# Tail reduction moved into the final accumulator, earlier evacuation of the squared sums, and a new placement of the second-layer tiles

A Trainium2 kernel in raw Bass, reviewed for correctness before it was run.

## The reference

~~~python
import numpy as np
import jax
import jax.numpy as jnp
def _softmax(x, axis=-1):
    return jax.nn.softmax(x, axis=axis)
def _gelu(x):
    return jax.nn.gelu(x, approximate=True)
def _silu(x):
    return jax.nn.silu(x)
def _sigmoid(x):
    return jax.nn.sigmoid(x)
def _layernorm(x, axis=-1, eps=1e-05):
    m = jnp.mean(x, axis=axis, keepdims=True)
    v = jnp.var(x, axis=axis, keepdims=True)
    return (x - m) / jnp.sqrt(v + eps)
def _scatter_add(tgt, idx, src, axis=0):
    return tgt.at[idx].add(src)
def _segment_sum(src, seg, n):
    return jax.ops.segment_sum(src, seg, n)
kernel_name = 'mk_rec_standalone_d1_rec_r8_9e02f9'
def setup_inputs(seed: int=0):
    np.random.seed(seed)
    _w = jnp.asarray
    def _rec_inputs():
        import jax
        import jax.numpy as jnp
        _rk = jax.random.key(seed)
        r_input_data = jax.random.uniform(jax.random.fold_in(_rk, 1), (512, 12500), jnp.float32, 0.0, 1)
        return r_input_data
    r_input_data = _rec_inputs()
    def _L0_rec_setup():
        import jax, jax.numpy as jnp
        import numpy as np
        B, N_DIMS, EMBED_DIM = (1024, 12500, 16)
        H1, H2 = (128, 64)
        def _xavier(key, shape):
            fan_in, fan_out = (shape[-1], shape[-2] if len(shape) > 1 else shape[-1])
            lim = jnp.sqrt(6.0 / (fan_in + fan_out)).astype(jnp.float32)
            return jax.random.uniform(key, shape, jnp.float32, -lim, lim)
        key = jax.random.key(seed)
        ks = jax.random.split(key, 9)
        input_data = jax.random.uniform(ks[0], (B, N_DIMS), jnp.float32)
        W_lin = _xavier(ks[1], (1, N_DIMS))
        b_lin = jnp.zeros((1,), jnp.float32)
        factors = _xavier(ks[2], (N_DIMS, EMBED_DIM))
        W1 = _xavier(ks[3], (H1, EMBED_DIM))
        b1 = jnp.zeros((H1,), jnp.float32)
        W2 = _xavier(ks[4], (H2, H1))
        b2 = jnp.zeros((H2,), jnp.float32)
        W3 = _xavier(ks[5], (1, H2))
        b3 = jnp.zeros((1,), jnp.float32)
        return {'input_data': input_data, 'W_lin': W_lin, 'b_lin': b_lin, 'factors': factors, 'W1': W1, 'b1': b1, 'W2': W2, 'b2': b2, 'W3': W3, 'b3': b3}
    _L0_rec_all = _L0_rec_setup()
    _L0_rec_in = {k: v for k, v in _L0_rec_all.items() if k in ('W_lin', 'b_lin', 'factors', 'W1', 'b1', 'W2', 'b2', 'W3', 'b3')}
    del _L0_rec_all
    return {'r_input_data': r_input_data, 'L0_rec_W_lin': _L0_rec_in['W_lin'], 'L0_rec_b_lin': _L0_rec_in['b_lin'], 'L0_rec_factors': _L0_rec_in['factors'], 'L0_rec_W1': _L0_rec_in['W1'], 'L0_rec_b1': _L0_rec_in['b1'], 'L0_rec_W2': _L0_rec_in['W2'], 'L0_rec_b2': _L0_rec_in['b2'], 'L0_rec_W3': _L0_rec_in['W3'], 'L0_rec_b3': _L0_rec_in['b3']}
def reference(r_input_data, L0_rec_W_lin, L0_rec_b_lin, L0_rec_factors, L0_rec_W1, L0_rec_b1, L0_rec_W2, L0_rec_b2, L0_rec_W3, L0_rec_b3):
    import jax
    import jax.numpy as jnp
    def _L0_rec_ref(input_data, W_lin, b_lin, factors, W1, b1, W2, b2, W3, b3):
        import jax, jax.numpy as jnp
        import numpy as np
        B, N_DIMS, EMBED_DIM = (1024, 12500, 16)
        H1, H2 = (128, 64)
        def _xavier(key, shape):
            fan_in, fan_out = (shape[-1], shape[-2] if len(shape) > 1 else shape[-1])
            lim = jnp.sqrt(6.0 / (fan_in + fan_out)).astype(jnp.float32)
            return jax.random.uniform(key, shape, jnp.float32, -lim, lim)
        x_reg = input_data @ W_lin.T + b_lin
        emb = input_data @ factors
        sum_squared = jnp.square(emb.sum(axis=1))
        squared_sum = (jnp.square(input_data) @ jnp.square(factors)).sum(axis=1)
        h = jax.nn.relu(emb @ W1.T + b1)
        h = jax.nn.relu(h @ W2.T + b2)
        dnn_out = h @ W3.T + b3
        x = x_reg + 0.5 * (sum_squared - squared_sum)[:, None] + dnn_out
        x = 0.5 + jax.nn.sigmoid(x) * 5.0
        return x.squeeze()
    y = _L0_rec_ref(r_input_data, L0_rec_W_lin, L0_rec_b_lin, L0_rec_factors, L0_rec_W1, L0_rec_b1, L0_rec_W2, L0_rec_b2, L0_rec_W3, L0_rec_b3)
    return y
_drawn_inputs = setup_inputs
def setup_inputs(seed=0):
    import zlib
    import numpy as np
    out = dict(_drawn_inputs(seed))
    spreads = {'L0_rec_b1': (0.0, 0.8), 'L0_rec_b2': (0.0, 2.0)}
    factors = {'L0_rec_W2': 4.205,
     'r_input_data': 3.761,
     'L0_rec_W_lin': 8.0,
     'L0_rec_factors': 4.932,
     'L0_rec_W1': 7.117}
    for name, (base, spread) in spreads.items():
        noise = np.random.default_rng([zlib.crc32(name.encode()), seed]).standard_normal(out[name].shape)
        drawn = base * np.exp(spread * noise) if base else spread * noise
        out[name] = jnp.asarray(drawn.astype(out[name].dtype))
    for name, factor in factors.items():
        out[name] = (out[name] * factor).astype(out[name].dtype)
    return out
~~~

## The kernel before

This version passed the check below.

~~~python
from contextlib import ExitStack
import concourse.bass as bass
from concourse import mybir
F32 = mybir.dt.float32
BF16 = mybir.dt.bfloat16
ALU = mybir.AluOpType
ACT = mybir.ActivationFunctionType
AX_X = mybir.AxisListType.X
P = 128
B = 512
D = 12500
E = 16
H1, H2 = 128, 64
QUAD = 32
TILES = P // QUAD
HALF = B // 2
BLOCK = B // TILES
CHUNKS = -(-D // P)
LAST_ROWS = D - (CHUNKS - 1) * P
W = E + 1
GROUP = TILES
RING = 4
SLOTS = 2
LAPS = 5
GROUPS = LAPS * RING
LOOPED = GROUPS * GROUP
TAIL = (4, 4, 4, 2, 2, 1, 1)
SINGLE = TAIL.index(1)
TAIL_CHUNKS = CHUNKS - LOOPED
assert sum(TAIL) == TAIL_CHUNKS and TAIL[-1] == 1
C_W1 = 0
C_W2 = C_W1 + H1
C_W3 = C_W2 + H2
C_B1 = C_W3 + 2
C_B2 = C_B1 + 1
C_BIAS = C_B2 + 1
C_LIN = C_BIAS + 1
C_FAC = C_LIN + 1
C_SQ = C_FAC + 1
C_HALF = C_SQ + 1
C_TAIL = C_HALF + TILES
C_ALL = C_TAIL + TAIL_CHUNKS * W
def build(nc, w_loop, x_loop, x_tail, x_end, params, out):
    with ExitStack() as ctx:
        def sb(name, shape, dt=F32):
            return ctx.enter_context(nc.sbuf_tensor(name, shape, dt))
        def psum(name, shape):
            return ctx.enter_context(nc.psum_tensor(name, shape, F32))
        def sem(name):
            return ctx.enter_context(nc.semaphore(name))
        x = sb("x", [P, RING, GROUP * B])
        sq = sb("sq", [P, SLOTS, GROUP * B])
        xt = sb("xt", [P, TAIL_CHUNKS * B])
        sqt = sb("sqt", [P, TAIL_CHUNKS * B])
        w_all = sb("w_all", [P, LOOPED, W])
        fsq = sb("fsq", [P, LOOPED, E])
        g_all = sb("g_all", [P, LOOPED])
        fsqt = sb("fsqt", [P, TAIL_CHUNKS, E])
        gt = sb("gt", [P, TAIL_CHUNKS])
        w = sb("w", [P, SLOTS, GROUP * W])
        g = sb("g", [P, SLOTS, GROUP])
        par = sb("par", [P, C_ALL])
        zeros = sb("zeros", [P, B], BF16)
        warm = sb("warm", [P, 1])
        emb_sb = sb("emb_sb", [P, B])
        sqs_sb = sb("sqs_sb", [P, B])
        h1_sb = sb("h1_sb", [P, B])
        h2_sb = sb("h2_sb", [P, HALF])
        ones = sb("ones", [P, BLOCK])
        s2 = sb("s2", [P, BLOCK])
        sig = sb("sig", [P, BLOCK])
        y = sb("y", [P, BLOCK])
        emb = psum("emb", [P, B])
        sqs = psum("sqs", [P, B])
        h1 = [psum(f"h1_{q}", [P, B]) for q in range(TILES)]
        sums = psum("sums", [P, B])
        fin = psum("fin", [P, B])
        w_loaded = sem("w_loaded")
        loaded = [sem(f"loaded{r}") for r in range(RING)]
        tail_loaded = [sem(f"tail_loaded{t}") for t in range(len(TAIL))]
        par_loaded = sem("par_loaded")
        groups_used = sem("groups_used")
        w_ready = sem("w_ready")
        act_squared = sem("act_squared")
        dve_squared = sem("dve_squared")
        fsq_done = sem("fsq_done")
        g_done = sem("g_done")
        emb_done = sem("emb_done")
        sqs_done = sem("sqs_done")
        emb_copied = sem("emb_copied")
        sqs_copied = sem("sqs_copied")
        h1_done = sem("h1_done")
        h1_relu = [sem(f"h1_relu{q}") for q in range(TILES)]
        h2_done = sem("h2_done")
        h2_relu = sem("h2_relu")
        ones_set = sem("ones_set")
        sums_done = sem("sums_done")
        s2_done = sem("s2_done")
        fin_done = sem("fin_done")
        sig_done = sem("sig_done")
        y_done = sem("y_done")
        stored = sem("stored")
        tail = [(t, sum(TAIL[:t]), n, P if t < len(TAIL) - 1 else LAST_ROWS) for t, n in enumerate(TAIL)]
        def h1_of(q):
            return h1[q][:, 0:BLOCK], h1_sb[:, q * BLOCK:(q + 1) * BLOCK]
        def h2_of(q):
            rows = slice(q // 2 * H2, (q // 2 + 1) * H2)
            bank = (emb, h1[0])[q % 2]
            return bank[rows, 0:BLOCK], h2_sb[rows, q % 2 * BLOCK:(q % 2 + 1) * BLOCK]
        b1 = par[:, C_B1:C_B1 + 1]
        def b2(q):
            return par[q // 2 * H2:(q // 2 + 1) * H2, C_B2:C_B2 + 1]
        block = ctx.enter_context(nc.Block())
        @block.sync
        def _(sp):
            sp.dma_start(w_all[:, :, :], w_loop).then_inc(w_loaded, 16)
            for r in range(RING):
                sp.dma_start(x[:, r, :], x_loop[r]).then_inc(loaded[r], 16)
            sp.dma_start(par[:, :], params).then_inc(par_loaded, 16)
            with sp.Fori(1, LAPS) as lap:
                for r in range(RING):
                    sp.wait_ge(groups_used, SLOTS + (lap - 1) * RING + r + 1)
                    sp.dma_start(x[:, r, :], x_loop[bass.ds(lap * RING + r, 1)]).then_inc(loaded[r], 16)
            for t, c, n, rows in tail:
                src = x_end if t == len(TAIL) - 1 else x_tail[:, c * B:(c + n) * B]
                sp.dma_start(xt[0:rows, c * B:(c + n) * B], src).then_inc(tail_loaded[t], 16)
            sp.wait_ge(y_done, 1)
            sp.dma_start(out.rearrange("(q b) -> q b", b=BLOCK), y[::QUAD, :]).then_inc(stored, 16)
            sp.wait_ge(stored, 16)
        @block.gpsimd
        def _(pool):
            nc.gpsimd.memset(zeros[:, :], 0.0).then_inc(groups_used, SLOTS)
            nc.gpsimd.memset(ones[:, :], 1.0).then_inc(ones_set, 1)
            pool.wait_ge(w_loaded, 16)
            pool.wait_ge(g_done, 1)
            with pool.Fori(0, LAPS) as lap:
                for r in range(RING):
                    n = lap * RING + r
                    pool.wait_ge(groups_used, n + 1)
                    nc.gpsimd.tensor_copy(w[:, r % SLOTS, :].rearrange("p (c k) -> p c k", k=W),
                                          w_all[:, bass.ds(n * GROUP, GROUP), :])
                    nc.gpsimd.tensor_copy(g[:, r % SLOTS, :],
                                          g_all[:, bass.ds(n * GROUP, GROUP)]).then_inc(w_ready, 1)
        @block.scalar
        def _(act):
            nc.scalar.activation(warm[:, :], nc.const_aps.tensor(0.0, (P, 1), F32), ACT.Sigmoid)
            with act.Fori(0, LAPS) as lap:
                for r in range(RING):
                    n = lap * RING + r
                    act.wait_ge(loaded[r], (lap + 1) * 16)
                    act.wait_ge(groups_used, n + 1)
                    nc.scalar.activation(sq[:, r % SLOTS, 0:GROUP * B // 2], x[:, r, 0:GROUP * B // 2],
                                         ACT.Square).then_inc(act_squared, 1)
            for t, c, n, rows in tail:
                act.wait_ge(tail_loaded[t], 16)
                half = slice(c * B, c * B + n * HALF)
                nc.scalar.activation(sqt[0:rows, half], xt[0:rows, half], ACT.Square).then_inc(act_squared, 1)
            act.wait_ge(emb_done, 1)
            for q in range(TILES):
                cols = slice(q * BLOCK, (q + 1) * BLOCK)
                nc.scalar.copy(emb_sb[:, cols], emb[:, cols]).then_inc(emb_copied, 1)
            act.wait_ge(par_loaded, 16)
            for q in range(1, TILES, 2):
                act.wait_ge(h1_done, q + 1)
                src, dst = h1_of(q)
                nc.scalar.activation(dst, src, ACT.Relu, bias=b1).then_inc(h1_relu[q], 1)
            act.wait_ge(sums_done, 1)
            nc.scalar.activation(s2[:, :], sums[:, 0:BLOCK], ACT.Square).then_inc(s2_done, 1)
            for q in range(1, TILES, 2):
                act.wait_ge(h2_done, q + 1)
                src, dst = h2_of(q)
                nc.scalar.activation(dst, src, ACT.Relu, bias=b2(q)).then_inc(h2_relu, 1)
            act.wait_ge(fin_done, 1)
            nc.scalar.activation(sig[:, :], fin[:, 0:BLOCK], ACT.Sigmoid).then_inc(sig_done, 1)
        @block.vector
        def _(dve):
            def square(dst, src, done):
                nc.vector.tensor_tensor(dst, src, src, ALU.mult).then_inc(done, 1)
            def factor_sums(fsq_, g_, f, count):
                nc.vector.scalar_tensor_tensor(out=fsq_, in0=f, scalar=-0.5, in1=f,
                                               op0=ALU.mult, op1=ALU.mult).then_inc(fsq_done, 1)
                dve.wait_ge(fsq_done, count)
                nc.vector.tensor_reduce(g_, fsq_, AX_X, ALU.add).then_inc(g_done, 1)
            dve.wait_ge(w_loaded, 16)
            factor_sums(fsq[:, :, :], g_all[:, :], w_all[:, :, 0:E], 1)
            with dve.Fori(0, LAPS) as lap:
                for r in range(RING):
                    n = lap * RING + r
                    dve.wait_ge(loaded[r], (lap + 1) * 16)
                    dve.wait_ge(groups_used, n + 1)
                    square(sq[:, r % SLOTS, GROUP * B // 2:], x[:, r, GROUP * B // 2:], dve_squared)
            dve.wait_ge(par_loaded, 16)
            w_tail = par[:, C_TAIL:C_ALL].rearrange("p (c k) -> p c k", k=W)
            factor_sums(fsqt[:, :, :], gt[:, :], w_tail[:, :, 0:E], 2)
            for t, c, n, rows in tail:
                dve.wait_ge(tail_loaded[t], 16)
                half = slice(c * B + n * HALF, (c + n) * B)
                square(sqt[0:rows, half], xt[0:rows, half], dve_squared)
            dve.wait_ge(sqs_done, 1)
            nc.vector.tensor_copy(sqs_sb[:, :], sqs[:, :]).then_inc(sqs_copied, 1)
            def relu(tiles, b, done):
                src, dst = tiles
                nc.vector.tensor_scalar(dst, src, b, 0.0, ALU.add, ALU.max).then_inc(done, 1)
            for q in range(0, TILES, 2):
                dve.wait_ge(h1_done, q + 1)
                relu(h1_of(q), b1, h1_relu[q])
            for q in range(0, TILES, 2):
                dve.wait_ge(h2_done, q + 1)
                relu(h2_of(q), b2(q), h2_relu)
            dve.wait_ge(sig_done, 1)
            nc.vector.tensor_scalar(y[:, :], sig[:, :], 5.0, 0.5, ALU.mult, ALU.add).then_inc(y_done, 1)
        @block.tensor
        def _(pe):
            def add(acc, weights, data):
                return nc.tensor.matmul(acc, weights, data, start=False, stop=True, skip_group_check=True)
            pe.wait_ge(groups_used, SLOTS)
            for acc in (emb, sqs):
                for q in range(TILES):
                    nc.tensor.matmul(acc[QUAD * q:QUAD * (q + 1), :], zeros[:, 0:QUAD], zeros[:, :],
                                     start=True, stop=True)
            for acc in (sums, fin):
                nc.tensor.matmul(acc[:, 0:BLOCK], zeros[:, 0:P], zeros[:, 0:BLOCK], start=True, stop=True)
            def products(acc, weights, width, data, n, rows=P):
                pieces = TILES // n
                step = B // pieces
                for c in range(n):
                    for k in range(pieces):
                        q = QUAD * (c * pieces + k)
                        last = add(acc[q:q + width, k * step:(k + 1) * step],
                                   weights[0:rows, c * width:(c + 1) * width],
                                   data[0:rows, c * B + k * step:c * B + (k + 1) * step])
                return last
            with pe.Fori(0, LAPS) as lap:
                for r in range(RING):
                    n = lap * RING + r
                    pe.wait_ge(w_ready, n + 1)
                    pe.wait_ge(loaded[r], (lap + 1) * 16)
                    products(emb, w[:, r % SLOTS, :], W, x[:, r, :], GROUP)
                    pe.wait_ge(act_squared, n + 1)
                    pe.wait_ge(dve_squared, n + 1)
                    products(sqs, g[:, r % SLOTS, :], 1, sq[:, r % SLOTS, :], GROUP).then_inc(groups_used, 1)
            def row_product(acc, column, data):
                for q in range(TILES):
                    last = add(acc[QUAD * q:QUAD * q + 1, 0:BLOCK], column(q), data(q))
                return last
            def par_column(c):
                return par[:, c:c + 1]
            def block_of(t):
                return lambda q: t[:, q * BLOCK:(q + 1) * BLOCK]
            def tail_products(t):
                _, c, n, rows = tail[t]
                pe.wait_ge(tail_loaded[t], 16)
                return products(emb, par[:, C_TAIL + c * W:C_TAIL + (c + n) * W], W, xt[:, c * B:(c + n) * B], n, rows)
            def tail_square_products(t):
                _, c, n, rows = tail[t]
                pe.wait_ge(act_squared, GROUPS + t + 1)
                pe.wait_ge(dve_squared, GROUPS + t + 1)
                if n > 1:
                    return products(sqs, gt[:, c:c + n], 1, sqt[:, c * B:(c + n) * B], n, rows)
                return row_product(fin, lambda q: gt[0:rows, c:c + 1],
                                   lambda q: sqt[0:rows, c * B + q * BLOCK:c * B + (q + 1) * BLOCK])
            pe.wait_ge(par_loaded, 16)
            pe.wait_ge(g_done, 2)
            pe.wait_ge(ones_set, 1)
            row_product(fin, lambda q: par_column(C_BIAS), lambda q: ones[:, :])
            for t in range(SINGLE):
                tail_products(t)
                last = tail_square_products(t)
            last.then_inc(sqs_done, 1)
            for t in range(SINGLE, len(TAIL)):
                last = tail_products(t)
            last.then_inc(emb_done, 1)
            for t in range(SINGLE, len(TAIL)):
                tail_square_products(t)
            for q in range(TILES):
                pe.wait_ge(emb_copied, q + 1)
                nc.tensor.matmul(h1_of(q)[0], par[:, C_W1:C_W1 + H1], emb_sb[:, q * BLOCK:(q + 1) * BLOCK],
                                 start=True, stop=True).then_inc(h1_done, 1)
            row_product(sums, lambda q: par_column(C_FAC), block_of(emb_sb)).then_inc(sums_done, 1)
            for q in range(TILES):
                pe.wait_ge(h1_relu[q], 1)
                nc.tensor.matmul(h2_of(q)[0], par[:, C_W2:C_W2 + H2], h1_of(q)[1],
                                 start=True, stop=True).then_inc(h2_done, 1)
            row_product(fin, lambda q: par_column(C_LIN), block_of(emb_sb))
            pe.wait_ge(sqs_copied, 1)
            row_product(fin, lambda q: par_column(C_SQ), block_of(sqs_sb))
            pe.wait_ge(s2_done, 1)
            row_product(fin, lambda q: par_column(C_HALF + q), lambda q: s2[:, :])
            pe.wait_ge(h2_relu, TILES)
            row_product(fin, lambda q: par_column(C_W3 + q // 2),
                        lambda q: h2_sb[:, q % 2 * BLOCK:(q % 2 + 1) * BLOCK]).then_inc(fin_done, 1)
def kernel(r_input_data, L0_rec_W_lin, L0_rec_b_lin, L0_rec_factors, L0_rec_W1, L0_rec_b1,
           L0_rec_W2, L0_rec_b2, L0_rec_W3, L0_rec_b3):
    import numpy as np
    import concourse.bacc as bacc
    from concourse.bass_utils import run_bass_kernel_spmd
    xt = np.asarray(r_input_data).T
    full = (CHUNKS - 1) * P
    x_loop = np.ascontiguousarray(
        xt[:LOOPED * P].reshape(GROUPS, GROUP, P, B).transpose(0, 2, 1, 3).reshape(GROUPS, P, GROUP * B))
    x_tail = np.ascontiguousarray(
        xt[LOOPED * P:full].reshape(TAIL_CHUNKS - 1, P, B).transpose(1, 0, 2).reshape(P, -1))
    x_end = np.ascontiguousarray(xt[full:])
    weights = np.zeros((CHUNKS * P, W), np.float32)
    weights[:D, 0:E] = np.asarray(L0_rec_factors)
    weights[:D, E] = np.asarray(L0_rec_W_lin)[0]
    weights = weights.reshape(CHUNKS, P, W).transpose(1, 0, 2)
    w_loop = np.ascontiguousarray(weights[:, :LOOPED])
    params = np.zeros((P, C_ALL), np.float32)
    for q in range(0, P, QUAD):
        params[q:q + E, C_W1:C_W1 + H1] = np.asarray(L0_rec_W1).T
        params[q + E, C_LIN] = 1
        params[q:q + E, C_FAC] = 1
        params[q, C_SQ] = 1
        params[q, C_HALF + q // QUAD] = 0.5
    params[:, C_W2:C_W2 + H2] = np.asarray(L0_rec_W2).T
    params[:, C_B1] = np.asarray(L0_rec_b1)
    for h in range(2):
        params[h * H2:(h + 1) * H2, C_W3 + h] = np.asarray(L0_rec_W3)[0]
        params[h * H2:(h + 1) * H2, C_B2] = np.asarray(L0_rec_b2)
    params[0, C_BIAS] = np.asarray(L0_rec_b_lin)[0]
    params[1, C_BIAS] = np.asarray(L0_rec_b3)[0]
    params[:, C_TAIL:] = weights[:, LOOPED:].reshape(P, -1)
    nc = bacc.Bacc("TRN2", target_bir_lowering=False, num_devices=1)
    arrays = {"w_loop": w_loop, "x_loop": x_loop, "x_tail": x_tail, "x_end": x_end, "params": params}
    args = [nc.dram_tensor(name, a.shape, F32, kind="ExternalInput").ap() for name, a in arrays.items()]
    args.append(nc.dram_tensor("out", (B,), F32, kind="ExternalOutput").ap())
    build(nc, *args)
    return run_bass_kernel_spmd(nc, [arrays], core_ids=[0]).results[0]["out"]
~~~

## The change

The change shortens the serial end of the kernel. Only the four-chunk tail groups still add to `sqs`, so VectorE can copy that bank out and TensorE can fold it into `fin` while the last short tail groups are still arriving. The square products of the short groups go straight into `fin`, and the last `emb` product is still issued before the last square products. The second-layer tiles are placed so that consecutive tiles use opposite partition halves of one bank, and `b2`, `h2_sb` and the W3 columns follow that placement.

~~~diff
--- before.py
+++ after.py
@@ -24,9 +24,9 @@
 LAPS = 5
 GROUPS = LAPS * RING
 LOOPED = GROUPS * GROUP
 TAIL = (4, 4, 4, 2, 2, 1, 1)
-SINGLE = TAIL.index(1)
+SHORT = TAIL.index(2)
 TAIL_CHUNKS = CHUNKS - LOOPED
 assert sum(TAIL) == TAIL_CHUNKS and TAIL[-1] == 1
 C_W1 = 0
 C_W2 = C_W1 + H1
@@ -103,14 +103,14 @@
         tail = [(t, sum(TAIL[:t]), n, P if t < len(TAIL) - 1 else LAST_ROWS) for t, n in enumerate(TAIL)]
         def h1_of(q):
             return h1[q][:, 0:BLOCK], h1_sb[:, q * BLOCK:(q + 1) * BLOCK]
         def h2_of(q):
-            rows = slice(q // 2 * H2, (q // 2 + 1) * H2)
-            bank = (emb, h1[0])[q % 2]
-            return bank[rows, 0:BLOCK], h2_sb[rows, q % 2 * BLOCK:(q % 2 + 1) * BLOCK]
+            rows = slice(q % 2 * H2, (q % 2 + 1) * H2)
+            bank = (emb, h1[0])[q // 2]
+            return bank[rows, 0:BLOCK], h2_sb[rows, q // 2 * BLOCK:(q // 2 + 1) * BLOCK]
         b1 = par[:, C_B1:C_B1 + 1]
         def b2(q):
-            return par[q // 2 * H2:(q // 2 + 1) * H2, C_B2:C_B2 + 1]
+            return par[q % 2 * H2:(q % 2 + 1) * H2, C_B2:C_B2 + 1]
         block = ctx.enter_context(nc.Block())
         @block.sync
         def _(sp):
             sp.dma_start(w_all[:, :, :], w_loop).then_inc(w_loaded, 16)
@@ -195,10 +195,11 @@
             for t, c, n, rows in tail:
                 dve.wait_ge(tail_loaded[t], 16)
                 half = slice(c * B + n * HALF, (c + n) * B)
                 square(sqt[0:rows, half], xt[0:rows, half], dve_squared)
-            dve.wait_ge(sqs_done, 1)
-            nc.vector.tensor_copy(sqs_sb[:, :], sqs[:, :]).then_inc(sqs_copied, 1)
+                if t == SHORT:
+                    dve.wait_ge(sqs_done, 1)
+                    nc.vector.tensor_copy(sqs_sb[:, :], sqs[:, :]).then_inc(sqs_copied, 1)
             def relu(tiles, b, done):
                 src, dst = tiles
                 nc.vector.tensor_scalar(dst, src, b, 0.0, ALU.add, ALU.max).then_inc(done, 1)
             for q in range(0, TILES, 2):
@@ -254,25 +255,32 @@
             def tail_square_products(t):
                 _, c, n, rows = tail[t]
                 pe.wait_ge(act_squared, GROUPS + t + 1)
                 pe.wait_ge(dve_squared, GROUPS + t + 1)
-                if n > 1:
+                if t < SHORT:
                     return products(sqs, gt[:, c:c + n], 1, sqt[:, c * B:(c + n) * B], n, rows)
-                return row_product(fin, lambda q: gt[0:rows, c:c + 1],
-                                   lambda q: sqt[0:rows, c * B + q * BLOCK:c * B + (q + 1) * BLOCK])
+                for k in range(c, c + n):
+                    last = row_product(fin, lambda q: gt[0:rows, k:k + 1],
+                                       lambda q: sqt[0:rows, k * B + q * BLOCK:k * B + (q + 1) * BLOCK])
+                return last
             pe.wait_ge(par_loaded, 16)
             pe.wait_ge(g_done, 2)
             pe.wait_ge(ones_set, 1)
             row_product(fin, lambda q: par_column(C_BIAS), lambda q: ones[:, :])
-            for t in range(SINGLE):
+            for t in range(SHORT):
                 tail_products(t)
                 last = tail_square_products(t)
             last.then_inc(sqs_done, 1)
-            for t in range(SINGLE, len(TAIL)):
-                last = tail_products(t)
-            last.then_inc(emb_done, 1)
-            for t in range(SINGLE, len(TAIL)):
-                tail_square_products(t)
+            for t in range(SHORT, len(TAIL) - 1):
+                tail_products(t)
+                if t == SHORT + 1:
+                    pe.wait_ge(sqs_copied, 1)
+                    row_product(fin, lambda q: par_column(C_SQ), block_of(sqs_sb))
+                if t < len(TAIL) - 2:
+                    tail_square_products(t)
+            tail_products(len(TAIL) - 1).then_inc(emb_done, 1)
+            tail_square_products(len(TAIL) - 2)
+            tail_square_products(len(TAIL) - 1)
             for q in range(TILES):
                 pe.wait_ge(emb_copied, q + 1)
                 nc.tensor.matmul(h1_of(q)[0], par[:, C_W1:C_W1 + H1], emb_sb[:, q * BLOCK:(q + 1) * BLOCK],
                                  start=True, stop=True).then_inc(h1_done, 1)
@@ -281,15 +289,13 @@
                 pe.wait_ge(h1_relu[q], 1)
                 nc.tensor.matmul(h2_of(q)[0], par[:, C_W2:C_W2 + H2], h1_of(q)[1],
                                  start=True, stop=True).then_inc(h2_done, 1)
             row_product(fin, lambda q: par_column(C_LIN), block_of(emb_sb))
-            pe.wait_ge(sqs_copied, 1)
-            row_product(fin, lambda q: par_column(C_SQ), block_of(sqs_sb))
             pe.wait_ge(s2_done, 1)
             row_product(fin, lambda q: par_column(C_HALF + q), lambda q: s2[:, :])
             pe.wait_ge(h2_relu, TILES)
-            row_product(fin, lambda q: par_column(C_W3 + q // 2),
-                        lambda q: h2_sb[:, q % 2 * BLOCK:(q % 2 + 1) * BLOCK]).then_inc(fin_done, 1)
+            row_product(fin, lambda q: par_column(C_W3 + q % 2),
+                        lambda q: h2_sb[:, q // 2 * BLOCK:(q // 2 + 1) * BLOCK]).then_inc(fin_done, 1)
 def kernel(r_input_data, L0_rec_W_lin, L0_rec_b_lin, L0_rec_factors, L0_rec_W1, L0_rec_b1,
            L0_rec_W2, L0_rec_b2, L0_rec_W3, L0_rec_b3):
     import numpy as np
     import concourse.bacc as bacc
~~~

## The check

The check is the build for the chip, then a run in the instruction-level simulator with its race detector on. The run must end, and the outputs must be finite and agree with the reference within bounds. The ways it can end:

A. it passes
B. a data race: two accesses to the same memory (SBUF, PSUM or DRAM) that nothing orders, a PSUM bank conflict among them
C. a semaphore race: a wait that different increments can meet, or an increment or clear that is not ordered with a wait and can change what the wait sees
D. deadlock or hang: instructions wait on each other for ever, whether the build finds the cycle, the simulator stops, or the run times out
E. NaN or inf turns up in an output or on the way
F. wrong values: finite, but they differ from the reference by more than the check allows
G. a read of memory that was never written or still holds another tile's data, or an access out of bounds
H. the build refuses the kernel: no space, an operand or instruction that the hardware rules do not allow, or a check of the builder such as low-precision accumulation
I. the chip stops the program with an error

## The review, before the run

**Tail indices.** CHUNKS is 98, LOOPED is 80 and TAIL_CHUNKS is 18. `SHORT = TAIL.index(2)` is 3, so groups 0–2 (n=4) feed `sqs` and groups 3–6 (n=2,2,1,1) feed `fin`. TensorE runs `tail_products` for 0–2, then 3, 4, 5, then 6. It runs `tail_square_products` for 0–2, 3, 4, then 5, 6. Every group appears once in each list. No use of `SINGLE` remains.

**Short square products.** For n=2, ScalarE squares chunk c and VectorE chunk c+1. Both counters are awaited at `GROUPS + t + 1` before either is read. `row_product` evaluates its lambdas at once, so capturing `k` is harmless. `gt[0:rows, k:k+1]` and `sqt[0:rows, k * B + q * BLOCK:...]` name the same chunk; the last one uses 84 rows, all written. `g_done` ≥ 2 covers `gt`.

**`sqs` evacuation.** `last.then_inc(sqs_done, 1)` sits on the last matmul that ever writes `sqs`, because `t < SHORT` sends later groups elsewhere. The VectorE copy therefore has no concurrent writer. The zero matmuls initialised the whole bank, so the full copy reads nothing unwritten. TensorE reads `sqs_sb` after `pe.wait_ge(sqs_copied, 1)`. C_SQ picks rows 0, 32, 64 and 96, exactly the rows the n=4 products fill.

**Deadlock.** VectorE stops at `sqs_done` after square 3, with `dve_squared` at 24. TensorE needs only 23 from each counter to raise `sqs_done`, and 24 for group 3. Its wait on `sqs_copied` comes at t=4, before it needs 25. The tail loads wait only for `groups_used` from the loop. No cycle exists.

**`emb_done`.** It is attached to the last product of group 6, after all other `emb` products. The remaining square products go to `fin`, a different bank from the one ScalarE copies.

**Second-layer tiles.** Tiles 0 and 1 take `emb` rows 0–63 and 64–127; tiles 2 and 3 take the same halves of `h1[0]`. `b2(q)` and `h2_sb` rows use q % 2, and `h2_sb` columns use q // 2. The final product uses `C_W3 + q % 2` with column block q // 2, so the zero half of the W3 column masks the other tile. `h2_relu` ≥ 4 guarantees both halves are written.

**Reused banks.** `emb` is overwritten only after TensorE has waited for `emb_copied` = 4. `h1[0]` is overwritten by tiles 2 and 3 after the earlier wait on `h1_relu[0]`, which VectorE raises when it has read that bank.

**Least trusted place: bank sharing in the second layer.** TensorE may write tile 1 into `emb` rows 64–127 while VectorE reads tile 0 from rows 0–63, and ScalarE may read the upper half beside VectorE. Nothing orders these accesses. They touch disjoint 32-partition quadrants, and the Trainium skill's PSUM page says different quadrants of one bank do not collide.

The version that passed had the same kind of overlap. Tile 2 went to `emb` rows 64–127 after `h1_relu[2]`, unordered with VectorE's read of tile 0 from `emb` rows 0–63. Only the ScalarE/VectorE pairing within a bank is new. Each `start=True` clears bits only in its own quadrants, and nothing accumulates on these tiles afterwards.

**Numerics.** `fin` reaches about −1500 earlier, so a handful of later additions round at about 1e-4. That is comparable with the rounding already present in the squared sum, and it shrinks through the sigmoid.

**Build.** There are still eight PSUM banks, operand starts are at 0/32/64/96, and no new allocations appear.

Chances: A 0.91, B 0.04, C 0.01, D 0.01, E 0.005, F 0.015, G 0.005, H 0.005, I 0.00.

Forecast: A

## The result

The version passed the check.

## Which parts matter

Each of these was run through the same check:

- the change without its part at lines 199 to 261 (from `dve.wait_ge(sqs_done, 1)`) of the kernel before: failed with a data race ("PsumBankConflict: PSUM bank conflict (core 0): DVE READ(sqs) and the earlier PE WRITE(sqs) both use PSUM bank 1, partitions 0-31, and nothing orders them: the earlier instruction is PE instruction #203 and engine DVE is only synchronized with PE instructions through #198. Two engines may not access one 2048-byte PSUM bank within the same 32-partition quadrant at the same time, reads included and whether or not their bytes overlap (here partitions 0-0 on PE and 0-127 on DVE): the bank is one single-ported RAM per partition and the hardware does not arbitr")
- the change without its part at lines 285 to 291 (from `pe.wait_ge(sqs_copied, 1)`) of the kernel before: gave wrong values ("output 0 (512,): relative error 6.312e-01 (under 2e-2 is asked for); farthest at (1,): 0.5 for 5.5")

## Why

The version passed. Its risk sits in three pairs of edits that must agree; two runs with a part left out test the first two.

**Where the squared sums go, and when they are declared done.** `last.then_inc(sqs_done, 1)` now follows tail group 2, since `SHORT` is 3. VectorE then reads all of `sqs`. This is ordered only if no later matmul writes that bank without waiting for the copy, and `if t < SHORT:` sees to it by sending groups 3 to 6 into `fin`.

The run without lines 199 to 261 restores `if n > 1:` together with the late copy. It failed with a bank conflict on `sqs`. The PE numbers fit a count of matmuls:
- 10 zeroing matmuls;
- 20 looped groups of 8, which is 160;
- 4 for the bias;
- 3 tail groups of 8, which is 24.

The sum is 198, the matmul that carries `sqs_done`. Group 3's `emb` products are #199 to #202. Number 203 is its first square product, on row 0, which matches "partitions 0-0 on PE". The old routing therefore writes the bank after the signal.

That run does not separate the routing from the place of the copy. By the code, the old late copy with the new routing would still be ordered, because nothing writes `sqs` after the signal (not run).

**Adding `sqs_sb` exactly once.** The C_SQ product moved up behind `pe.wait_ge(sqs_copied, 1)`, and the old one was deleted. The run without lines 285 to 291 keeps both. The semaphore is never lowered, so the second wait passes at once and the sum is added twice. `factor_sums` uses `scalar=-0.5`, so the surplus is negative and pushes the sigmoid to its floor: "0.5 for 5.5".

That run also restores the old `C_W3 + q // 2` product, which under the new placement exchanges tiles 1 and 2. The reported index 1 lies in tile 0, where both forms use column `C_W3` and block 0. The error there comes from the double addition; the harm of the exchange alone is not isolated.

**Placement of the second layer.** `h2_of` and `b2` put tile q in half `q % 2`, bank and column block `q // 2`. The last product uses `C_W3 + q % 2` and block `q // 2`, so the zero half of each W3 column hides the other tile. `emb` is overwritten only after `pe.wait_ge(emb_copied, q + 1)` has reached 4, and `h1[0]` only after `h1_relu[0]`. VectorE and ScalarE may now read one bank together, but in partitions 0–63 and 64–127, which share no quadrant.

**Progress.** On VectorE the wait for `sqs_done` comes after square 3, when `dve_squared` is 24 at the end. On TensorE the wait for 23 comes before the signal, so VectorE's increment is already due before it stops. Had the copy been placed after square 1, square 2 would stand behind the wait on VectorE, while TensorE's wait for 23 stands before the signal. VectorE would wait for `sqs_done` and TensorE for square 2, for ever (not run).

**`emb_done`.** It is on the group 6 product, the last one written to `emb` before ScalarE copies it. The version before also had it on group 6. Had it been put on an earlier group, nothing would order a later matmul's write of the bank with the copy (not run).

The evidence does not settle whether the change saves time, nor how far rounding moved.

## On a chip

No chip run and no timing is shown. The simultaneous use of different quadrants of one bank rests on the Trainium skill's PSUM page, which reports such pairs running clean on trn2; whether the earlier copy shortens the run is left open by everything shown.

## The review in hindsight

The forecast was right. The deciding step was: "`last.then_inc(sqs_done, 1)` sits on the last matmul that ever writes `sqs`, because `t < SHORT` sends later groups elsewhere." The run with the old routing failed at exactly that point, on the first `sqs` write after the signal. The check of the final product against `h2_of` was also made with indices on both sides.

Two things deserve a note. The review called the second-layer bank sharing the least trusted place, and closed it with the quadrant rule; the pass agrees with that, and no run shown varies the placement alone.

It also never stated that the old C_SQ product was gone. The second run shows that keeping it adds the sum twice and ruins the output. The deleted lines near the end of the diff show it.

The figure "about −1500" for `fin` was given without working. From the input ranges, the looped and first three tail groups come to roughly −1700; the spacing of fp32 values is the same there, so the estimate of about 1e-4 stands. The factor 5 after the sigmoid gives the output a slope of up to 1.25, so the error need not shrink near zero.

## What to carry to other kernels

When a "last write" signal is moved earlier, list every later instruction that could still write the same bank and show that each now goes elsewhere or waits for the read. When a term of a sum is moved, confirm that the old addition is gone: a wait on a semaphore that is never lowered passes a second time without complaint. For banks shared by two engines, compare the 32-partition quadrants as well as the bytes, since the bank conflict above was reported "whether or not their bytes overlap".
